# A change to a kernel

A Trainium2 kernel in raw Bass. Each change is traced through the code before it is run; then its result is given, and at the end why.

## The inputs

The reference program's inputs, by name, type and shape:

~~~text
x: float32 [4, 256, 128]
ctx_1024: float32 [4, 256, 128]
L0_attn_Wq: float32 [128, 128]
L0_attn_Wk: float32 [128, 128]
L0_attn_Wv: float32 [128, 128]
L0_attn_Wo: float32 [128, 128]
L0_xattn_W_kv: float32 [128, 256]
L0_xattn_W_q: float32 [128, 128]
L0_xattn_W_proj: float32 [128, 128]
L0_xattn_b_proj: float32 [128]
L0_ffn_gate_w: float32 [128, 8]
L0_ffn_w1: float32 [8, 128, 512]
L0_ffn_b1: float32 [8, 512]
L0_ffn_w2: float32 [8, 512, 128]
L0_ffn_b2: float32 [8, 128]
~~~

## The kernel

This version passes the check below. Parts that the changes do not touch are left out, as marked.

~~~python
from contextlib import ExitStack
import concourse.bass as bass
from concourse import mybir
ALU = mybir.AluOpType
ACT = mybir.ActivationFunctionType
AX_X = mybir.AxisListType.X
F32 = mybir.dt.float32
BF16 = mybir.dt.bfloat16
U32 = mybir.dt.uint32
NB, S, D = 4, 256, 128
P = 128
NT = S // P
NH, HD = 16, 8
NG, GH = 4, 4
NE, TOPK, FF = 8, 2, 512
NC = FF // P
NPART = 3
BLOCK = NPART * HD
ROWS = NPART * BLOCK
NFILL = NPART * NPART
MAXROW = ROWS
VW = 32
VC = HD + 1
SCALE = float(HD) ** -0.5
EPS = 1e-5
NHID = 4
UP_EARLY = 8
WARM = 16
MASKED = -2.0 ** 100
FFN_STEPS = ((-11, "u0"), (-10, "u1"), (-9, "u2"), (-8, "u3"), (-4, "u4"), (-3, "u5"), (-2, "u6"), (-1, "u7"),
             (1, "g0 g1"), (2, "d0 g2 d1"), (3, "d2 g3"), (4, "g4 g5 d3 d4"), (5, "s0 g6 g7 d5"), (6, "u8 d6"),
             (8, "d7 u9 d8"), (9, "s1 u10 d9 u11 d10 d11 s2"),
             (10, "u12 u13 d12 u14 d13 u15 d14 d15 s3"))
LAG = 11
NJOB = 2 * NB
GRP_UNITS = (3, 4)
def plan():
    extra = {}
    def put(half, *step):
        extra.setdefault(half, []).append(step)
    start = [("ln_stats", 0, 0), ("ln_apply", 0, 0), ("ln_turn", 0, 0), ("ln_stats", 0, 1), ("ln_apply", 0, 1),
             ("ln_stats", 0, 2), ("ln_stats", 0, 3), ("constants", 0, 0), ("qk_self", 0, 0), ("ln_turn", 0, 1),
             ("qk_cast", 0, 0), ("qk_self", 0, 1), ("ln_apply", 0, 2), ("ln_apply", 0, 3), ("stack_fill", 0, 0),
             ("stack_fill", 0, 1), ("keep_warm", 0, 0)]
    put(0, "ln_turn", 0, 2)
    put(1, "ln_turn", 0, 3)
    put(1, "qk_self", 0, 2)
    put(2, "ctx_turn", 1, 0)
    put(2, "v_self", 0, 0)
    put(3, "k_cross", 1, 0)
    put(3, "ctx_turn", 1, 1)
    put(4, "k_cross", 1, 1)
    put(4, "v_cross", 1, 0)
    put(5, "qk_self", 0, 3)
    put(5, "v_cross", 1, 1)
    put(6, "ctx_turn", 1, 2)
    put(7, "k_cross", 1, 2)
    put(7, "ctx_turn", 1, 3)
    put(8, "k_cross", 1, 3)
    put(9, "v_cross", 1, 2)
    put(10, "v_cross", 1, 3)
    for b, half in ((2, 7), (3, 12)):
        put(half, "stack_write", 0, b)
        put(half + 1, "stack_read", 0, b)
    for b in range(NB):
        put(16 + 3 * b, "k_split", 1, b)
        put(17 + 3 * b, "stack_write_k", 1, b)
    for b in range(1, NB):
        put(8 * b + 1, "v_self", 0, b)
    for j in range(NJOB):
        s, b = divmod(j, NB)
        n = 2 * NG * j
        put(n + 2 * NG, "max_rows", s, b)
        m = n + LAG + 10
        put(m, "o_turn", s, b)
        put(m + 1, "o_back", s, b)
        put(m + 2, "o_proj", s, b)
        put(m + 2, "ln_stats", s + 1, b)
        put(m + 3, "ln_apply", s + 1, b)
# ... lines 80 to 88 left out
    last = 2 * NG * NJOB + LAG
    for half, names in FFN_STEPS:
# ... lines 91 to 98 left out
    order = list(start)
    for half in range(last + 24):
        units = []
        for kind, m in (("scores_max", half), ("scores_exp", half - LAG)):
# ... lines 103 to 105 left out
                units += [(u - 2 * h, (kind, s, b, n % NG, u)) for u in range(2 * h, min(2 * h + 2, GRP_UNITS[s]))]
        order += [step for _, step in sorted(units, key=lambda unit: unit[0])]
        n, h = divmod(half - LAG - 2, 2)
        if 0 <= n < NJOB * NG:
            order.append(("values", *divmod(n // NG, NB), n % NG, h))
        order += extra.get(half, [])
    uses = {"ln_turn": 1, "qk_self": 1, "v_self": 1, "ctx_turn": 1, "k_cross": 1, "v_cross": 1, "q_cross": 1,
            "max_rows": 1, "o_turn": 2, "o_back": 1, "o_proj": 1, "route": 1}
    count, total, steps = [0, 0], 0, []
    a_unit = b_unit = 0
    norms = {}
    for kind, s, b, *g in order:
        misc = []
        first_qk = kind == "qk_self" and b < 2
        for _ in range(0 if first_qk else uses.get(kind, 0)):
            bank = total % 2
            count[bank] += 1
            misc.append((bank, count[bank]))
            total += 1
        st = dict(kind=kind, s=s, b=b, g=g[0] if g else 0, u=g[1] if len(g) > 1 else 0, misc=misc, unit=0,
                  norm=norms.get(kind, 0))
# ... lines 127 to 135 left out
def a_units_until(job):
    return sum(NG * GRP_UNITS[j // NB] for j in range(job + 1))
def b_units_until(group):
    return sum(GRP_UNITS[n // (NG * NB)] for n in range(group + 1))
def build(nc, x, ctx_in, w_self, w_cross, b_proj, rope, gate_w, w1_biases, w2, out):
    steps, a_total, b_total = plan()
    use = {(st["kind"], st["s"], st["b"]): st["misc"] for st in steps if st["misc"]}
    scratch = nc.dram_tensor("scratch", [2, NB, 2, NPART, P, S], BF16).ap()
    with ExitStack() as ctx:
        def sb(name, shape, dt=F32):
            return ctx.enter_context(nc.sbuf_tensor(name, shape, dt))
        def sem(name):
            return ctx.enter_context(nc.semaphore(name))
        def sems(name, n=NB):
            return [sem(f"{name}{i}") for i in range(n)]
        res = sb("res", [P, NB, NT, D])
        ctx_tok = sb("ctx_tok", [P, NB, NT, D])
        wQK = sb("wQK", [P, 2, D])
# ... lines 154 to 159 left out
        ident16 = sb("ident16", [P, P], BF16)
        mask16 = sb("mask16", [P, GH, P], BF16)
        mask16T = sb("mask16T", [P, GH, P], BF16)
        ones = sb("ones", [P, P])
        neg_half = sb("neg_half", [P, NT])
        euler = sb("euler", [P, NE])
# ... lines 166 to 169 left out
        xnT = sb("xnT", [P, NB, S])
        ctxT = sb("ctxT", [P, NB, S])
        rot = sb("rot", [P, 2, 2, 2, S])
        kc = sb("kc", [P, NB, S])
        hid = sb("hid", [P, NHID, NC, S])
        parts = hid[:, 0:3].rearrange("p n c t -> p (n c t)").bitcast(BF16).rearrange(
            "p (b w i t) -> p b w i t", b=NB, w=2, i=NPART)
        parts_ctx = sb("parts_ctx", [P, NB, NPART, S], BF16)
        stackQ = sb("stackQ", [MAXROW + 2, NB, NH, S], BF16)
        stackK = sb("stackK", [MAXROW + 2, NB, NH, S], BF16)
        ones16 = sb("ones16", [P, S], BF16)
        V = sb("V", [P, 2, NB, NT, NH, VC])
        negmax = sb("negmax", [P, NB, NH, NT])
        maxT = sb("maxT", [NT * NH, NB, 2, P], BF16)
        E = sb("E", [P, 3, GH, NT, S])
# ... lines 185 to 192 left out
        NW = 6
        w1s = sb("w1s", [P, NW, FF + NC])
        w2s = sb("w2s", [P, NW, NC, D])
        psA = ctx.enter_context(nc.psum_tensor("psA", [P, 2, 512], F32))
        psB = ctx.enter_context(nc.psum_tensor("psB", [P, 2, 512], F32))
        psV = ctx.enter_context(nc.psum_tensor("psV", [P, 2, 512], F32))
        psM = ctx.enter_context(nc.psum_tensor("psM", [P, 2, 512], F32))
        def up_bank(q):
            if q < UP_EARLY:
                return psA[:, q % 2]
            return (psA[:, 0], psA[:, 1], psB[:, 0], psB[:, 1])[(q - UP_EARLY) % 4]
        def sum_bank(b):
            return psV[:, b % 2]
        x_in, ctx_loaded = sems("x_in"), sem("ctx_loaded")
        wQK_in, wVO_in, wC_in, rope_in = sem("wQK_in"), sem("wVO_in"), sem("wC_in"), sem("rope_in")
        gate_in, bproj_in = sem("gate_in"), sem("bproj_in")
        ident_set, consts, v_init, v_zeroed = sem("ident_set"), sem("consts"), sem("v_init"), sem("v_zeroed")
        ones16_set, ones_in = sem("ones16_set"), sem("ones_in")
        misc_full, misc_taken = sems("misc_full", 2), sems("misc_taken", 2)
        var_ready, rstd_ready, xn_ready = sem("var_ready"), sem("rstd_ready"), sem("xn_ready")
        parts_k_self, parts_q_self = sems("parts_k_self"), sems("parts_q_self")
        scr_k_self, scr_q_self = sems("scr_k_self"), sems("scr_q_self")
        parts_k, parts_q, scr_k = sems("parts_k"), sems("parts_q"), sems("scr_k")
        rope_first, qk_full = sem("rope_first"), sem("qk_full")
        first_sum, first_rest = sem("first_sum"), sem("first_rest")
        q_in, k_in, maxrow_in = sems("q_in"), sems("k_in"), sems("maxrow_in")
        a_full, a_taken = sem("a_full"), sem("a_taken")
        b_full, b_taken = sem("b_full"), sem("b_taken")
# ... lines 221 to 224 left out
        b2_in, bias2_added = sems("b2_in"), sem("bias2_added")
        w1_in, w2_in, w2_scaled = sems("w1_in", NW), sems("w2_in", NW), sem("w2_scaled")
        up_full, gelu_done, down_done = sem("up_full"), sem("gelu_done"), sem("down_done")
        up_taken, y_taken = sem("up_taken"), sem("y_taken")
        stored = sem("stored")
        dve_own, pool_own = sem("dve_own"), sem("pool_own")
        block = ctx.enter_context(nc.Block())
        @block.sync
        def _(sp):
            for b in range(NB):
                sp.dma_start(res[:, b], x[b].rearrange("(t p) d -> p t d", p=P)).then_inc(x_in[b], 16)
                if b == 0:
                    sp.dma_start(wQK[:, :, :], w_self[:, 0:2, :]).then_inc(wQK_in, 16)
                    sp.dma_start(rope_sb[:, :, :], rope).then_inc(rope_in, 16)
            sp.dma_start(ctx_tok[:, :, :, :],
                         ctx_in.rearrange("b (t p) d -> p (b t) d", p=P)).then_inc(ctx_loaded, 16)
            sp.dma_start(wVO[:, :, :], w_self[:, 4:6, :]).then_inc(wVO_in, 16)
            sp.dma_start(wC[:, :, :], w_cross).then_inc(wC_in, 16)
            sp.dma_start(gate_sb[:, :], gate_w).then_inc(gate_in, 16)
            sp.dma_start(bproj[:, :], b_proj.partition_broadcast(P)).then_inc(bproj_in, 16)
            def write_parts(s, b, which, src, done):
                sp.dma_start(scratch[s, b, which].rearrange("i p t -> p i t"), src).then_inc(done, 16)
            def read_q(s, b):
                src = scratch[s, b, 0]
                thrice = bass.AP(src.tensor, src.offset, [[NH * S, NPART * HD], [0, NPART], [1, NH * S]])
                sp.dma_start(stackQ[0:ROWS, b], thrice).then_inc(q_in[b], 16)
            def fill_k(b, i, r, ready):
                sp.wait_ge(ready, r + 1)
                sp.dma_start(stackK[i * BLOCK + r:(i + 1) * BLOCK:NPART, b], parts[:, b, 1, r]).then_inc(k_in[b], 16)
            def fill_q(b, i, r, ready):
                sp.wait_ge(ready, i + 1)
                sp.dma_start(stackQ[i * BLOCK + r:(i + 1) * BLOCK:NPART, b], parts[:, b, 0, i]).then_inc(q_in[b], 16)
            def read_k(s, b):
                src = scratch[s, b, 1]
                by_part = bass.AP(src.tensor, src.offset, [[NH * S, HD], [P * S, NPART], [1, NH * S]])
                for i in range(NPART):
                    r = i * NPART * HD
                    sp.dma_start(stackK[r:r + NPART * HD, b], by_part).then_inc(k_in[b], 16)
            sp.wait_ge(ones16_set, 1)
            for i in range(2):
                half = ones16[i * P // 2:(i + 1) * P // 2, :]
                sp.dma_start(stackK[MAXROW + i:MAXROW + i + 1].rearrange("o b h t -> o (b h) t"),
                             half).then_inc(ones_in, 16)
            for st in steps:
                kind, s, b = st["kind"], st["s"], st["b"]
                if kind == "stack_fill" and s == 0:
                    for r in range(NPART):
                        for i in range(NPART):
                            fill_k(b, i, r, parts_k_self[b])
                if kind == "stack_fill" and (s == 1 or b > 0):
                    for i in range(NPART):
                        for r in range(NPART):
                            fill_q(b, i, r, parts_q[b] if s == 1 else parts_q_self[b])
                if kind == "stack_write" and s == 0:
                    sp.wait_ge(parts_k_self[b], NPART)
                    write_parts(0, b, 1, parts[:, b, 1], scr_k_self[b])
                    sp.wait_ge(parts_q_self[b], NPART)
                    write_parts(0, b, 0, parts[:, b, 0], scr_q_self[b])
                if kind == "stack_read" and s == 0:
                    sp.wait_ge(scr_k_self[b], 16)
                    read_k(s, b)
                    sp.wait_ge(scr_q_self[b], 16)
                    read_q(s, b)
                if kind == "stack_write_k":
                    sp.wait_ge(parts_k[b], NPART)
                    write_parts(s, b, 1, parts_ctx[:, b], scr_k[b])
                if kind == "stack_read_k":
                    sp.wait_ge(b_full, b_units_until(NG * (b + 1) - 1))
                    sp.wait_ge(scr_k[b], 16)
                    read_k(s, b)
                if kind == "max_rows":
                    sp.wait_ge(misc_taken[st["misc"][0][0]], st["misc"][0][1])
                    for i in range(2):
                        sp.dma_start(stackQ[MAXROW + i:MAXROW + i + 1, b].rearrange("o h (t q) -> o (h t) q", t=NT),
# ... lines 299 to 322 left out
        def _(pool):
            own = [0]
            def then(ins):
                own[0] += 1
                ins.then_inc(pool_own, 1)
                pool.wait_ge(pool_own, own[0])
            def split(src, dst, ready):
                pool.tensor_copy(dst[:, 0], src).then_inc(ready, 1)
                pool.wait_ge(ready, 1)
                then(pool.tensor_tensor(src, src, dst[:, 0], ALU.subtract))
                pool.tensor_copy(dst[:, 1], src).then_inc(ready, 1)
                pool.wait_ge(ready, 2)
                pool.tensor_tensor(dst[:, 2], src, dst[:, 1], ALU.subtract).then_inc(ready, 1)
            def constants():
                pool.memset(euler[:, :], 2.718281828459045).then_inc(consts, 1)
                then(pool.memset(ident16[:, :], 0.0))
                pool.affine_select(out=ident16[:, :], in_=ident16[:, :], compare_op=ALU.not_equal, fill=1.0, base=0,
                                   pattern=[[-1, P]], channel_multiplier=1).then_inc(consts, 1)
                for m, sign in ((mask16, 1), (mask16T, -1)):
                    then(pool.memset(m[:, :, :], 0.0))
                    pool.affine_select(out=m[:, :, :], in_=m[:, :, :], compare_op=ALU.is_ge, fill=MASKED, base=0,
                                       pattern=[[0, GH], [-sign, P]], channel_multiplier=sign).then_inc(consts, 1)
            then(pool.memset(neg_half[:, :], -0.5))
            then(pool.memset(ident[:, :], 0.0))
            pool.affine_select(out=ident[:, :], in_=ident[:, :], compare_op=ALU.not_equal, fill=1.0, base=0,
                               pattern=[[-1, P]], channel_multiplier=1).then_inc(ident_set, 1)
            pool.memset(ones16[:, :], 1.0).then_inc(ones16_set, 1)
            pool.memset(V[:, :, :, :, :, HD:VC].rearrange("p w b t h o -> p (w b t) (h o)"), 1.0).then_inc(v_init, 1)
            pool.memset(ones[:, :], 1.0).then_inc(consts, 1)
            def rsqrt_var(n, b):
                pool.wait_ge(var_ready, n + 1)
                then(pool.tensor_scalar(rstd[:, b, :], mv[:, b, :, 1], EPS, None, ALU.add))
                pool.tensor_tensor(rstd[:, b, :], rstd[:, b, :], neg_half[:, :], ALU.pow).then_inc(rstd_ready, 1)
                pool.wait_ge(rstd_ready, n + 1)
            for st in steps:
                kind, s, b, g, misc = st["kind"], st["s"], st["b"], st["g"], st["misc"]
                if kind == "ln_stats":
                    rsqrt_var(st["norm"], b)
                if kind == "constants":
                    constants()
                if kind == "qk_self" and b >= 2:
                    for bank, k in misc:
                        pool.wait_ge(misc_taken[bank], k)
                    for w, ready in ((1, parts_k_self[b]), (0, parts_q_self[b])):
                        cs, sn = rot[:, b % 2, 0, w], rot[:, b % 2, 1, w]
                        then(pool.tensor_tensor(cs, cs, sn, ALU.add))
                        split(cs, parts[:, b, w], ready)
                if kind == "q_cross":
                    if b == 0:
# ... lines 372 to 376 left out
                if kind == "k_split":
                    for bank, k in use[("k_cross", s, b)]:
                        pool.wait_ge(misc_taken[bank], k)
                    split(kc[:, b], parts_ctx[:, b], parts_k[b])
                if kind == "route":
                    bank, k = misc[0]
                    pool.wait_ge(misc_taken[bank], k)
                    pool.tensor_tensor(small[:, b, 1, 0:1], euler[:, 0:1], small[:, b, 0, 0:1],
                                       ALU.pow).then_inc(probs_ready, 1)
# ... lines 386 to 394 left out
        def _(dve):
            own = [0]
            def then(ins):
                own[0] += 1
                ins.then_inc(dve_own, 1)
                dve.wait_ge(dve_own, own[0])
            def split(src, dst, ready):
                dve.tensor_copy(dst[:, 0], src).then_inc(ready, 1)
                dve.wait_ge(ready, 1)
                then(dve.tensor_tensor(src, src, dst[:, 0], ALU.subtract))
                dve.tensor_copy(dst[:, 1], src).then_inc(ready, 1)
                dve.wait_ge(ready, 2)
                dve.tensor_tensor(dst[:, 2], src, dst[:, 1], ALU.subtract).then_inc(ready, 1)
            def rope_terms(bank, out, sem_done):
                h = P // 2
                raw = bank.rearrange("p (w t) -> p w t", w=2)
                cos = rope_sb[:, 0:1, :].to_broadcast([P, 2, S])
                dve.tensor_tensor(out[:, 0], raw, cos, ALU.mult)
                dve.tensor_tensor(out[0:h, 1], raw[h:P], rope_sb[0:h, 1:2, :].to_broadcast([h, 2, S]), ALU.mult)
                dve.tensor_tensor(out[h:P, 1], raw[0:h], rope_sb[h:P, 1:2, :].to_broadcast([h, 2, S]),
                                  ALU.mult).then_inc(sem_done, 1)
            dve.memset(psV[:, :, :], 0.0).then_inc(v_zeroed, 1)
            for st in steps:
# ... lines 418 to 429 left out
                if kind == "ln_apply":
                    dve.wait_ge(rstd_ready, st["norm"] + 1)
                    for t in range(NT):
                        last = dve.tensor_scalar(xn[:, b, t, :], res[:, b, t, :], mv[:, b, t, 0:1], rstd[:, b, t:t + 1],
                                                 ALU.subtract, ALU.mult)
                    last.then_inc(xn_ready, 1)
                if kind == "qk_self":
                    if b < 2:
                        if b == 0:
                            dve.wait_ge(rope_in, 16)
                        dve.wait_ge(qk_full, b + 1)
                        rope_terms(psB[:, b], rot[:, b], rope_first)
                        dve.wait_ge(rope_first, b + 1)
                        if b == 0:
                            both = ((1, parts_k_self[b]), (0, parts_q_self[b]))
                            for w, ready in both:
                                dve.tensor_tensor(rot[:, b, 0, w], rot[:, b, 0, w], rot[:, b, 1, w],
                                                  ALU.add).then_inc(first_sum, 1)
# ... lines 448 to 456 left out
                                                  ALU.subtract).then_inc(ready, 1)
                            continue
                        for w, ready in ((1, parts_k_self[b]), (0, parts_q_self[b])):
                            cs = rot[:, b, 0, w]
                            then(dve.tensor_tensor(cs, cs, rot[:, b, 1, w], ALU.add))
                            split(cs, parts[:, b, w], ready)
                    else:
                        bank, k = misc[0]
                        dve.wait_ge(misc_full[bank], k)
                        dve.wait_ge(parts_q_self[b - 2], NPART)
                        rope_terms(psM[:, bank], rot[:, b % 2], misc_taken[bank])
                if kind == "q_cross":
                    bank, k = misc[0]
                    dve.wait_ge(misc_full[bank], k)
                    qq, dst = rot[:, b % 2, 0, 0], parts[:, b, 0]
                    dve.tensor_copy(dst[:, 0], psM[:, bank, 0:S]).then_inc(parts_q[b], 1)
                    dve.wait_ge(parts_q[b], 1)
                    dve.tensor_tensor(qq, psM[:, bank, 0:S], dst[:, 0], ALU.subtract).then_inc(misc_taken[bank], 1)
                    dve.wait_ge(misc_taken[bank], k)
                    dve.tensor_copy(dst[:, 1], qq).then_inc(parts_q[b], 1)
                    dve.wait_ge(parts_q[b], 2)
                    dve.tensor_tensor(dst[:, 2], qq, dst[:, 1], ALU.subtract).then_inc(parts_q[b], 1)
                if kind == "scores_max":
                    u, bank = st["u"], unit % 2
                    dve.wait_ge(a_full, unit + 1)
                    if s == 0 and u == 0:
                        h, nh, t = g * GH, GH, 0
# ... lines 484 to 518 left out
                if kind == "route":
# ... lines 520 to 522 left out
                    then(dve.max(v[:, 4], psM[:, bank, 0:NE]))
                    dve.max_index(top_i[:, b, :], v[:, 4], psM[:, bank, 0:NE]).then_inc(chosen, 1)
                    dve.tensor_tensor(v[:, 0, 0:1], v[:, 4, 1:2], v[:, 4, 0:1], ALU.subtract).then_inc(misc_taken[bank], 1)
                if kind == "route_pick":
                    v = small[:, b]
# ... lines 528 to 536 left out
                                      ALU.mult).then_inc(w2_scaled, 1)
                if kind == "moe_up" and 2 * (b * TOPK + s) + g < UP_EARLY:
                    n = b * TOPK + s
                    q = 2 * n + g
                    if q == 0:
                        for i in range(NB):
                            dve.wait_ge(q_in[i], (16 * NFILL if i < 2 else 16) + 16 * NFILL)
                    dve.wait_ge(up_full, q + 1)
                    dve.tensor_copy(hid[:, n % NHID, 2 * g:2 * g + 2, :],
                                    up_bank(q).rearrange("p (c t) -> p c t", c=2)).then_inc(up_taken, 1)
                if kind == "moe_out":
                    dve.wait_ge(down_done, 2 * TOPK * (b + 1))
                    dve.wait_ge(bias2_added, b + 1)
# ... lines 550 to 552 left out
        def _(act):
            for st in steps:
                kind, s, b, g, misc, unit = st["kind"], st["s"], st["b"], st["g"], st["misc"], st["unit"]
                job = s * NB + b
                if kind == "ln_turn":
                    bank, k = misc[0]
                    act.wait_ge(misc_full[bank], k)
                    if s < 2:
                        act.activation(xnT[:, b, :], psM[:, bank, 0:S], ACT.Copy).then_inc(misc_taken[bank], 1)
                    else:
                        act.activation(xnT[:, b, :], psM[:, bank, 0:S], ACT.Copy,
                                       accum_out=seqsum[:, b, 0:1]).then_inc(misc_taken[bank], 1)
                if kind == "qk_cast":
                    for n, done in enumerate((first_sum, first_rest)):
                        for m, (w, ready) in enumerate(((1, parts_k_self[b]), (0, parts_q_self[b]))):
                            act.wait_ge(done, m + 1)
                            act.activation(parts[:, b, w, n], rot[:, b, 0, w], ACT.Copy).then_inc(ready, 1)
                if kind == "stack_fill" and s == 0 and b == 0:
                    for i in range(NPART):
                        for r in range(NPART):
                            act.wait_ge(parts_q_self[b], i + 1)
                            act.dma_start(stackQ[i * BLOCK + r:(i + 1) * BLOCK:NPART, b],
                                          parts[:, b, 0, i]).then_inc(q_in[b], 16)
                if kind == "ctx_turn":
                    bank, k = misc[0]
                    act.wait_ge(misc_full[bank], k)
                    act.activation(ctxT[:, b, :], psM[:, bank, 0:S], ACT.Copy).then_inc(misc_taken[bank], 1)
                if kind in ("v_self", "v_cross"):
                    bank, k = misc[0]
                    act.wait_ge(misc_full[bank], k)
                    act.activation(V[:, s, b, :, :, 0:HD],
                                   psM[:, bank, 0:S].rearrange("p (t h d) -> p t h d", t=NT, h=NH),
                                   ACT.Copy).then_inc(misc_taken[bank], 1)
                if kind == "k_cross":
                    bank, k = misc[0]
                    act.wait_ge(misc_full[bank], k)
                    act.activation(kc[:, b], psM[:, bank, 0:S], ACT.Copy).then_inc(misc_taken[bank], 1)
                if kind == "scores_exp":
                    grp = job * NG + g
                    u, bank = st["u"], unit % 2
                    if grp >= 3 and u == 0:
                        act.wait_ge(v_full, grp - 2)
                    act.wait_ge(b_full, unit + 1)
                    if s == 0 and u < 2:
# ... lines 597 to 631 left out
        def _(pe):
            def misc_free(bank, k):
                if k > 1:
                    pe.wait_ge(misc_taken[bank], k - 1)
            def taken(kind, s, b):
                for bank, k in use[(kind, s, b)]:
                    pe.wait_ge(misc_taken[bank], k)
            def turn(src, bank):
                for t in range(NT):
                    last = pe.transpose(psM[:, bank, t * P:(t + 1) * P], src[:, t, :], ident[:, :])
                return last
            for st in steps:
# ... lines 644 to 648 left out
                if kind == "ln_turn":
                    if s == 0 and b == 0:
                        pe.wait_ge(ident_set, 1)
                    pe.wait_ge(xn_ready, st["norm"] + 1)
                    turn(xn[:, b], bank).then_inc(misc_full[bank], 1)
                if kind == "qk_self":
                    if b == 0:
                        pe.wait_ge(wQK_in, 16)
                    taken("ln_turn", 0, b)
                    dst, full = (psB[:, b], qk_full) if b < 2 else (psM[:, bank], misc_full[bank])
                    for w in range(2):
                        last = pe.matmul(dst[:, w * S:(w + 1) * S], wQK[:, w, :], xnT[:, b, :], start=True, stop=True)
                    last.then_inc(full, 1)
                if kind == "v_self":
                    if b == 0:
                        pe.wait_ge(wVO_in, 16)
                    for t in range(NT):
                        last = pe.matmul(psM[:, bank, t * P:(t + 1) * P], xnT[:, b, t * P:(t + 1) * P], wVO[:, 0, :],
                                         start=True, stop=True)
                    last.then_inc(misc_full[bank], 1)
                if kind == "ctx_turn":
                    if b == 0:
                        pe.wait_ge(ctx_loaded, 16)
                    turn(ctx_tok[:, b], bank).then_inc(misc_full[bank], 1)
                if kind == "k_cross":
                    if b == 0:
                        pe.wait_ge(wC_in, 16)
                    taken("ctx_turn", 1, b)
                    pe.matmul(psM[:, bank, 0:S], wC[:, 1, :], ctxT[:, b, :], start=True,
                              stop=True).then_inc(misc_full[bank], 1)
                if kind == "v_cross":
                    for t in range(NT):
                        last = pe.matmul(psM[:, bank, t * P:(t + 1) * P], ctxT[:, b, t * P:(t + 1) * P], wC[:, 2, :],
                                         start=True, stop=True)
                    last.then_inc(misc_full[bank], 1)
                if kind == "q_cross":
                    taken("ln_turn", 1, b)
                    pe.matmul(psM[:, bank, 0:S], wC[:, 0, :], xnT[:, b, :], start=True,
                              stop=True).then_inc(misc_full[bank], 1)
                if kind == "keep_warm":
                    pe.wait_ge(consts, 5)
                    pe.wait_ge(parts_q_self[b], NPART)
                    for _ in range(WARM):
                        pe.matmul(psA[:, 0], ident16[:, :], mask16[:, :, :].rearrange("p h k -> p (h k)"), start=True,
                                  stop=True)
                if kind == "scores_max":
                    u, bank = st["u"], unit % 2
                    if g == 0 and u == 0:
                        own_fills = 16 * NFILL if b < 2 else 16
                        pe.wait_ge(q_in[b], own_fills + 16 * NFILL * s)
                        own_fills = 16 * NFILL if b < 2 else 16 * NPART
                        pe.wait_ge(k_in[b], own_fills + 16 * NPART * s)
                    if unit >= 2:
                        pe.wait_ge(a_taken, unit - 1)
                    if s == 0 and u == 0:
                        heads, t, keys = range(g * GH, (g + 1) * GH), 0, P
                    elif s == 0:
                        heads, t, keys = range(g * GH + 2 * (u - 1), g * GH + 2 * u), 1, S
# ... lines 707 to 717 left out
                if kind == "max_rows":
                    pe.wait_ge(a_taken, a_units_until(job))
                    pe.transpose(psM[0:NT * NH, bank, 0:P], negmax[:, b], ident[:, :]).then_inc(misc_full[bank], 1)
                if kind == "scores_exp":
                    u, bank = st["u"], unit % 2
                    if g == 0 and u == 0:
                        pe.wait_ge(maxrow_in[b], 32 * (s + 1))
                    if unit >= 2:
                        pe.wait_ge(b_taken, unit - 1)
                    if s == 0 and u < 2:
                        heads, t, q0 = range(g * GH + 2 * u, g * GH + 2 * u + 2), 0, 0
                    elif s == 0:
                        heads, t, q0 = range(g * GH, (g + 1) * GH), 1, P
                    else:
                        heads, t, q0 = range(g * GH + 2 * (u % 2), g * GH + 2 * (u % 2) + 2), u // 2, 0
                    n = S - q0
                    if unit == 0:
                        pe.wait_ge(ones_in, 32)
                    for i, h in enumerate(heads):
                        last = pe.matmul(psB[:, bank, i * n:(i + 1) * n], stackK[:, b, h, t * P:(t + 1) * P],
                                         stackQ[:, b, h, q0:S], start=(s == 1 or i == 0), stop=(s == 1),
                                         skip_group_check=True)
                    if s == 0:
                        blocks = psB[:, bank].rearrange("p (h q) -> p h q", h=len(heads))[:, :, 0:P]
                        last = pe.matmul(blocks, ident16[:, :], mask16T[:, 0:len(heads), :], start=False, stop=True,
# ... lines 743 to 823 left out
def kernel(x, ctx_1024, L0_attn_Wq, L0_attn_Wk, L0_attn_Wv, L0_attn_Wo, L0_xattn_W_kv, L0_xattn_W_q,
# ... lines 825 to 839 left out
    sign = np.where(np.arange(HD) < HD // 2, -1.0, 1.0).astype(np.float32)[:, None]
    rope = np.stack([np.repeat(np.cos(angle), NH, axis=0), np.repeat(np.sin(angle) * sign, NH, axis=0)], axis=1)
# ... lines 842 to 851 left out
    args = [nc.dram_tensor(k, v.shape, mybir.dt.from_np(v.dtype), kind="ExternalInput").ap() for k, v in arrays.items()]
    out = nc.dram_tensor("out_dram", (NB, S, D), F32, kind="ExternalOutput").ap()
# ... lines 854 to 857 left out
~~~

## The check

Each version is built for the chip and then run in the instruction-level simulator with its race detector on. The run must end, and the outputs must be finite and agree with the reference within bounds. A version can fail by a data race, a semaphore race, a deadlock, NaN or inf, wrong values, a read of memory that it has not written, or a refusal by the build. The simulator fills memory that was never written with NaN and refuses most reads of bytes that still belong to an earlier tile.

## Change 1, to the kernel above

~~~diff
--- before.py
+++ after.py
@@ -25,7 +25,7 @@
 EPS = 1e-5
 NHID = 4
 UP_EARLY = 8
-WARM = 16
+WARM = 10
 MASKED = -2.0 ** 100
 FFN_STEPS = ((-11, "u0"), (-10, "u1"), (-9, "u2"), (-8, "u3"), (-4, "u4"), (-3, "u5"), (-2, "u6"), (-1, "u7"),
              (1, "g0 g1"), (2, "d0 g2 d1"), (3, "d2 g3"), (4, "g4 g5 d3 d4"), (5, "s0 g6 g7 d5"), (6, "u8 d6"),
@@ -38,27 +38,32 @@
     extra = {}
     def put(half, *step):
         extra.setdefault(half, []).append(step)
-    start = [("ln_stats", 0, 0), ("ln_apply", 0, 0), ("ln_turn", 0, 0), ("ln_stats", 0, 1), ("ln_apply", 0, 1),
-             ("ln_stats", 0, 2), ("ln_stats", 0, 3), ("constants", 0, 0), ("qk_self", 0, 0), ("ln_turn", 0, 1),
-             ("qk_cast", 0, 0), ("qk_self", 0, 1), ("ln_apply", 0, 2), ("ln_apply", 0, 3), ("stack_fill", 0, 0),
-             ("stack_fill", 0, 1), ("keep_warm", 0, 0)]
+    start = [("ln_stats", 0, 0), ("constants", 0, 0), ("ln_apply", 0, 0), ("ln_turn", 0, 0), ("ln_stats", 0, 1),
+             ("constants", 0, 1), ("ln_apply", 0, 1), ("ln_stats", 0, 2), ("ln_stats", 0, 3), ("qk_self", 0, 0),
+             ("ln_turn", 0, 1), ("qk_cast", 0, 0), ("qk_self", 0, 1), ("stack_put", 0, 0), ("ctx_turn", 1, 0),
+             ("ctx_turn", 1, 1), ("keep_warm", 0, 0), ("stack_fill", 0, 0), ("stack_get", 0, 0), ("k_cross", 1, 0),
+             ("v_cross", 1, 0), ("keep_warm", 0, 1), ("stack_put", 0, 1), ("stack_fill", 0, 1), ("stack_get", 0, 1),
+             ("ln_apply", 0, 2)]
     put(0, "ln_turn", 0, 2)
-    put(1, "ln_turn", 0, 3)
-    put(1, "qk_self", 0, 2)
-    put(2, "ctx_turn", 1, 0)
-    put(2, "v_self", 0, 0)
-    put(3, "k_cross", 1, 0)
-    put(3, "ctx_turn", 1, 1)
+    put(1, "ln_apply", 0, 3)
+    put(1, "v_self", 0, 0)
+    put(2, "qk_self", 0, 2)
+    put(3, "rope", 0, 2)
+    put(3, "ln_turn", 0, 3)
     put(4, "k_cross", 1, 1)
-    put(4, "v_cross", 1, 0)
     put(5, "qk_self", 0, 3)
-    put(5, "v_cross", 1, 1)
-    put(6, "ctx_turn", 1, 2)
-    put(7, "k_cross", 1, 2)
-    put(7, "ctx_turn", 1, 3)
-    put(8, "k_cross", 1, 3)
-    put(9, "v_cross", 1, 2)
-    put(10, "v_cross", 1, 3)
+    put(6, "v_cross", 1, 1)
+    put(7, "ctx_turn", 1, 2)
+    put(7, "max_rows", 0, 0)
+    put(8, "rope", 0, 3)
+    put(9, "k_cross", 1, 2)
+    put(9, "ctx_turn", 1, 3)
+    put(10, "v_cross", 1, 2)
+    put(12, "k_cross", 1, 3)
+    put(13, "v_cross", 1, 3)
+    put(9, "stack_write", 0, 2)
+    put(10, "stack_read", 0, 2)
+    put(14, "stack_write", 0, 3)
     for b, half in ((2, 7), (3, 12)):
         put(half, "stack_write", 0, b)
         put(half + 1, "stack_read", 0, b)
@@ -70,7 +75,10 @@
     for j in range(NJOB):
         s, b = divmod(j, NB)
         n = 2 * NG * j
-        put(n + 2 * NG, "max_rows", s, b)
+        if j > 0:
+            put(n + 2 * NG, "max_rows", s, b)
+        if j == 1:
+            put(n + 2 * NG + 1, "stack_read", 0, 3)
         m = n + LAG + 10
         put(m, "o_turn", s, b)
         put(m + 1, "o_back", s, b)
@@ -109,15 +117,14 @@
         if 0 <= n < NJOB * NG:
             order.append(("values", *divmod(n // NG, NB), n % NG, h))
         order += extra.get(half, [])
-    uses = {"ln_turn": 1, "qk_self": 1, "v_self": 1, "ctx_turn": 1, "k_cross": 1, "v_cross": 1, "q_cross": 1,
+    uses = {"ln_turn": 1, "v_self": 1, "ctx_turn": 1, "k_cross": 1, "v_cross": 1, "q_cross": 1,
             "max_rows": 1, "o_turn": 2, "o_back": 1, "o_proj": 1, "route": 1}
     count, total, steps = [0, 0], 0, []
     a_unit = b_unit = 0
     norms = {}
     for kind, s, b, *g in order:
         misc = []
-        first_qk = kind == "qk_self" and b < 2
-        for _ in range(0 if first_qk else uses.get(kind, 0)):
+        for _ in range(uses.get(kind, 0)):
             bank = total % 2
             count[bank] += 1
             misc.append((bank, count[bank]))
@@ -197,6 +204,10 @@
         psB = ctx.enter_context(nc.psum_tensor("psB", [P, 2, 512], F32))
         psV = ctx.enter_context(nc.psum_tensor("psV", [P, 2, 512], F32))
         psM = ctx.enter_context(nc.psum_tensor("psM", [P, 2, 512], F32))
+        def own_q(b):
+            return 32 if b == 0 else 16
+        def own_k(b):
+            return 16 * NFILL if b < 2 else 16 * NPART
         def up_bank(q):
             if q < UP_EARLY:
                 return psA[:, q % 2]
@@ -211,7 +222,7 @@
         misc_full, misc_taken = sems("misc_full", 2), sems("misc_taken", 2)
         var_ready, rstd_ready, xn_ready = sem("var_ready"), sem("rstd_ready"), sem("xn_ready")
         parts_k_self, parts_q_self = sems("parts_k_self"), sems("parts_q_self")
-        scr_k_self, scr_q_self = sems("scr_k_self"), sems("scr_q_self")
+        scr_k_self, scr_q_self, scr_q_rest = sems("scr_k_self"), sems("scr_q_self"), sem("scr_q_rest")
         parts_k, parts_q, scr_k = sems("parts_k"), sems("parts_q"), sems("scr_k")
         rope_first, qk_full = sem("rope_first"), sem("qk_full")
         first_sum, first_rest = sem("first_sum"), sem("first_rest")
@@ -228,6 +239,9 @@
         up_taken, y_taken = sem("up_taken"), sem("y_taken")
         stored = sem("stored")
         dve_own, pool_own = sem("dve_own"), sem("pool_own")
+        def thrice(s, b, i, n):
+            src = scratch[s, b, 0, i:i + n]
+            return bass.AP(src.tensor, src.offset, [[NH * S, n * HD], [0, NPART], [1, NH * S]])
         block = ctx.enter_context(nc.Block())
         @block.sync
         def _(sp):
@@ -245,9 +259,7 @@
             def write_parts(s, b, which, src, done):
                 sp.dma_start(scratch[s, b, which].rearrange("i p t -> p i t"), src).then_inc(done, 16)
             def read_q(s, b):
-                src = scratch[s, b, 0]
-                thrice = bass.AP(src.tensor, src.offset, [[NH * S, NPART * HD], [0, NPART], [1, NH * S]])
-                sp.dma_start(stackQ[0:ROWS, b], thrice).then_inc(q_in[b], 16)
+                sp.dma_start(stackQ[0:ROWS, b], thrice(s, b, 0, NPART)).then_inc(q_in[b], 16)
             def fill_k(b, i, r, ready):
                 sp.wait_ge(ready, r + 1)
                 sp.dma_start(stackK[i * BLOCK + r:(i + 1) * BLOCK:NPART, b], parts[:, b, 1, r]).then_inc(k_in[b], 16)
@@ -271,10 +283,13 @@
                     for r in range(NPART):
                         for i in range(NPART):
                             fill_k(b, i, r, parts_k_self[b])
-                if kind == "stack_fill" and (s == 1 or b > 0):
+                if kind == "stack_fill" and s == 1:
                     for i in range(NPART):
                         for r in range(NPART):
-                            fill_q(b, i, r, parts_q[b] if s == 1 else parts_q_self[b])
+                            fill_q(b, i, r, parts_q[b])
+                if kind == "stack_get" and b == 1:
+                    sp.wait_ge(scr_q_self[b], 16)
+                    read_q(s, b)
                 if kind == "stack_write" and s == 0:
                     sp.wait_ge(parts_k_self[b], NPART)
                     write_parts(0, b, 1, parts[:, b, 1], scr_k_self[b])
@@ -333,15 +348,9 @@
                 pool.tensor_copy(dst[:, 1], src).then_inc(ready, 1)
                 pool.wait_ge(ready, 2)
                 pool.tensor_tensor(dst[:, 2], src, dst[:, 1], ALU.subtract).then_inc(ready, 1)
-            def constants():
-                pool.memset(euler[:, :], 2.718281828459045).then_inc(consts, 1)
-                then(pool.memset(ident16[:, :], 0.0))
-                pool.affine_select(out=ident16[:, :], in_=ident16[:, :], compare_op=ALU.not_equal, fill=1.0, base=0,
-                                   pattern=[[-1, P]], channel_multiplier=1).then_inc(consts, 1)
-                for m, sign in ((mask16, 1), (mask16T, -1)):
-                    then(pool.memset(m[:, :, :], 0.0))
-                    pool.affine_select(out=m[:, :, :], in_=m[:, :, :], compare_op=ALU.is_ge, fill=MASKED, base=0,
-                                       pattern=[[0, GH], [-sign, P]], channel_multiplier=sign).then_inc(consts, 1)
+            def causal(m, sign):
+                pool.affine_select(out=m[:, :, :], in_=m[:, :, :], compare_op=ALU.is_ge, fill=MASKED, base=0,
+                                   pattern=[[0, GH], [-sign, P]], channel_multiplier=sign).then_inc(consts, 1)
             then(pool.memset(neg_half[:, :], -0.5))
             then(pool.memset(ident[:, :], 0.0))
             pool.affine_select(out=ident[:, :], in_=ident[:, :], compare_op=ALU.not_equal, fill=1.0, base=0,
@@ -349,6 +358,9 @@
             pool.memset(ones16[:, :], 1.0).then_inc(ones16_set, 1)
             pool.memset(V[:, :, :, :, :, HD:VC].rearrange("p w b t h o -> p (w b t) (h o)"), 1.0).then_inc(v_init, 1)
             pool.memset(ones[:, :], 1.0).then_inc(consts, 1)
+            pool.memset(euler[:, :], 2.718281828459045).then_inc(consts, 1)
+            pool.memset(ident16[:, :], 0.0)
+            then(pool.memset(mask16[:, :, :], 0.0))
             def rsqrt_var(n, b):
                 pool.wait_ge(var_ready, n + 1)
                 then(pool.tensor_scalar(rstd[:, b, :], mv[:, b, :, 1], EPS, None, ALU.add))
@@ -358,11 +370,15 @@
                 kind, s, b, g, misc = st["kind"], st["s"], st["b"], st["g"], st["misc"]
                 if kind == "ln_stats":
                     rsqrt_var(st["norm"], b)
-                if kind == "constants":
-                    constants()
-                if kind == "qk_self" and b >= 2:
-                    for bank, k in misc:
-                        pool.wait_ge(misc_taken[bank], k)
+                if kind == "constants" and b == 0:
+                    pool.affine_select(out=ident16[:, :], in_=ident16[:, :], compare_op=ALU.not_equal, fill=1.0, base=0,
+                                       pattern=[[-1, P]], channel_multiplier=1).then_inc(consts, 1)
+                    causal(mask16, 1)
+                if kind == "constants" and b == 1:
+                    then(pool.memset(mask16T[:, :, :], 0.0))
+                    causal(mask16T, -1)
+                if kind == "rope":
+                    pool.wait_ge(rope_first, b + 1)
                     for w, ready in ((1, parts_k_self[b]), (0, parts_q_self[b])):
                         cs, sn = rot[:, b % 2, 0, w], rot[:, b % 2, 1, w]
                         then(pool.tensor_tensor(cs, cs, sn, ALU.add))
@@ -433,12 +449,14 @@
                         last = dve.tensor_scalar(xn[:, b, t, :], res[:, b, t, :], mv[:, b, t, 0:1], rstd[:, b, t:t + 1],
                                                  ALU.subtract, ALU.mult)
                     last.then_inc(xn_ready, 1)
-                if kind == "qk_self":
+                if kind == "rope" or (kind == "qk_self" and b < 2):
+                    if b == 0:
+                        dve.wait_ge(rope_in, 16)
+                    dve.wait_ge(qk_full, b + 1)
+                    if b >= 2:
+                        dve.wait_ge(parts_q_self[b - 2], NPART)
+                    rope_terms(psB[:, b % 2], rot[:, b % 2], rope_first)
                     if b < 2:
-                        if b == 0:
-                            dve.wait_ge(rope_in, 16)
-                        dve.wait_ge(qk_full, b + 1)
-                        rope_terms(psB[:, b], rot[:, b], rope_first)
                         dve.wait_ge(rope_first, b + 1)
                         if b == 0:
                             both = ((1, parts_k_self[b]), (0, parts_q_self[b]))
@@ -460,11 +478,6 @@
                             cs = rot[:, b, 0, w]
                             then(dve.tensor_tensor(cs, cs, rot[:, b, 1, w], ALU.add))
                             split(cs, parts[:, b, w], ready)
-                    else:
-                        bank, k = misc[0]
-                        dve.wait_ge(misc_full[bank], k)
-                        dve.wait_ge(parts_q_self[b - 2], NPART)
-                        rope_terms(psM[:, bank], rot[:, b % 2], misc_taken[bank])
                 if kind == "q_cross":
                     bank, k = misc[0]
                     dve.wait_ge(misc_full[bank], k)
@@ -540,7 +553,7 @@
                     q = 2 * n + g
                     if q == 0:
                         for i in range(NB):
-                            dve.wait_ge(q_in[i], (16 * NFILL if i < 2 else 16) + 16 * NFILL)
+                            dve.wait_ge(q_in[i], own_q(i) + 16 * NFILL)
                     dve.wait_ge(up_full, q + 1)
                     dve.tensor_copy(hid[:, n % NHID, 2 * g:2 * g + 2, :],
                                     up_bank(q).rearrange("p (c t) -> p c t", c=2)).then_inc(up_taken, 1)
@@ -567,12 +580,21 @@
                         for m, (w, ready) in enumerate(((1, parts_k_self[b]), (0, parts_q_self[b]))):
                             act.wait_ge(done, m + 1)
                             act.activation(parts[:, b, w, n], rot[:, b, 0, w], ACT.Copy).then_inc(ready, 1)
-                if kind == "stack_fill" and s == 0 and b == 0:
-                    for i in range(NPART):
-                        for r in range(NPART):
-                            act.wait_ge(parts_q_self[b], i + 1)
-                            act.dma_start(stackQ[i * BLOCK + r:(i + 1) * BLOCK:NPART, b],
-                                          parts[:, b, 0, i]).then_inc(q_in[b], 16)
+                if kind == "stack_put" and b == 0:
+                    act.wait_ge(parts_q_self[b], 2)
+                    act.dma_start(scratch[0, b, 0, 0:2].rearrange("i p t -> p i t"),
+                                  parts[:, b, 0, 0:2]).then_inc(scr_q_self[b], 16)
+                    act.wait_ge(parts_q_self[b], NPART)
+                    act.dma_start(scratch[0, b, 0, 2], parts[:, b, 0, 2]).then_inc(scr_q_rest, 16)
+                if kind == "stack_put" and b == 1:
+                    act.wait_ge(parts_q_self[b], NPART)
+                    act.dma_start(scratch[0, b, 0].rearrange("i p t -> p i t"),
+                                  parts[:, b, 0]).then_inc(scr_q_self[b], 16)
+                if kind == "stack_get" and b == 0:
+                    act.wait_ge(scr_q_self[b], 16)
+                    act.dma_start(stackQ[0:2 * BLOCK, b], thrice(0, b, 0, 2)).then_inc(q_in[b], 16)
+                    act.wait_ge(scr_q_rest, 16)
+                    act.dma_start(stackQ[2 * BLOCK:ROWS, b], thrice(0, b, 2, 1)).then_inc(q_in[b], 16)
                 if kind == "ctx_turn":
                     bank, k = misc[0]
                     act.wait_ge(misc_full[bank], k)
@@ -655,10 +677,12 @@
                     if b == 0:
                         pe.wait_ge(wQK_in, 16)
                     taken("ln_turn", 0, b)
-                    dst, full = (psB[:, b], qk_full) if b < 2 else (psM[:, bank], misc_full[bank])
+                    if b >= 2:
+                        pe.wait_ge(rope_first, b - 1)
                     for w in range(2):
-                        last = pe.matmul(dst[:, w * S:(w + 1) * S], wQK[:, w, :], xnT[:, b, :], start=True, stop=True)
-                    last.then_inc(full, 1)
+                        last = pe.matmul(psB[:, b % 2, w * S:(w + 1) * S], wQK[:, w, :], xnT[:, b, :], start=True,
+                                         stop=True)
+                    last.then_inc(qk_full, 1)
                 if kind == "v_self":
                     if b == 0:
                         pe.wait_ge(wVO_in, 16)
@@ -686,18 +710,15 @@
                     pe.matmul(psM[:, bank, 0:S], wC[:, 0, :], xnT[:, b, :], start=True,
                               stop=True).then_inc(misc_full[bank], 1)
                 if kind == "keep_warm":
-                    pe.wait_ge(consts, 5)
-                    pe.wait_ge(parts_q_self[b], NPART)
+                    pe.wait_ge(consts, 4)
                     for _ in range(WARM):
                         pe.matmul(psA[:, 0], ident16[:, :], mask16[:, :, :].rearrange("p h k -> p (h k)"), start=True,
                                   stop=True)
                 if kind == "scores_max":
                     u, bank = st["u"], unit % 2
                     if g == 0 and u == 0:
-                        own_fills = 16 * NFILL if b < 2 else 16
-                        pe.wait_ge(q_in[b], own_fills + 16 * NFILL * s)
-                        own_fills = 16 * NFILL if b < 2 else 16 * NPART
-                        pe.wait_ge(k_in[b], own_fills + 16 * NPART * s)
+                        pe.wait_ge(q_in[b], own_q(b) + 16 * NFILL * s)
+                        pe.wait_ge(k_in[b], own_k(b) + 16 * NPART * s)
                     if unit >= 2:
                         pe.wait_ge(a_taken, unit - 1)
                     if s == 0 and u == 0:
@@ -733,6 +754,9 @@
                     n = S - q0
                     if unit == 0:
                         pe.wait_ge(ones_in, 32)
+                        pe.wait_ge(consts, 5)
+                    if unit < 2:
+                        pe.wait_ge(rope_first, unit + 3)
                     for i, h in enumerate(heads):
                         last = pe.matmul(psB[:, bank, i * n:(i + 1) * n], stackK[:, b, h, t * P:(t + 1) * P],
                                          stackQ[:, b, h, q0:S], start=(s == 1 or i == 0), stop=(s == 1),
~~~

### Trace

1. The diff, hunk by hunk.
- `WARM` 16 to 10: fewer warm-up matmuls into psA bank 0.
- `start` and the `put` lines: reordered; new kinds `stack_put`, `stack_get`, `rope`; new `stack_write` (0,2) at 9, `stack_read` (0,2) at 10, `stack_write` (0,3) at 14. The loop over `((2, 7), (3, 12))` is an unchanged context line.
- `max_rows` (0,0) moves from half 8 to 7; `stack_read` (0,3) is added at j == 1.
- `uses` loses `qk_self`: it takes no psM bank.
- `own_q`, `own_k`, `thrice`, `scr_q_rest` are new.
- SP: b = 1 Q fill becomes scratch plus `read_q`; ACT does b = 0 in two pieces.
- Pool: constants split; `rope` waits on `rope_first`.
- DVE: all ropes read psB.
- PE: `qk_self` into psB with `rope_first` waits; `keep_warm` waits `consts` 4; `scores_exp` waits `consts` 5 and `rope_first`.

2. Constants. Pool increments `consts` in order: `ones` 1, `euler` 2, `ident16` 3, `mask16` 4, `mask16T` 5. Is `ident16` zeroed before its select? Its memset has no wait of its own, but `then(pool.memset(mask16...))` follows and waits for completion. Each Q7 core serves its instructions in order, so completion of the mask memset on all cores follows the `ident16` memset. `keep_warm` reads `ident16` and `mask16` at 4. `mask16T` is read after `if unit == 0: ... pe.wait_ge(consts, 5)`. Closed.

3. psB reuse. `qk_self` b = 2 writes bank 0 after `pe.wait_ge(rope_first, b - 1)` = 1, the DVE's finished read for b = 0; b = 3 waits 2 for bank 1. DVE `rope` b = 2 waits `qk_full` 3, b = 3 waits 4. Then `scores_exp` unit 0 waits `rope_first` 3 before bank 0, and unit 1 waits 4 before bank 1. `rope` (0,3) sits at half 8, while the first exp unit is at half 11, so PE has already issued both `qk_self` steps (2 and 5). No cycle, and the bank is free.

4. rot reuse. DVE waits `parts_q_self[b - 2]` at NPART before overwriting `rot[:, b % 2]`. For b = 0 the Q parts are the last readers in each loop; for b = 1 the K split precedes the Q split on the same DVE. Pool starts its adds at `rope_first >= b + 1`. Ordered.

5. Q fill for b = 0 and 1. ACT writes parts 0 and 1 to scratch after `parts_q_self[0]` reaches 2, and part 2 after 3; the reads wait `scr_q_self[0] >= 16` and `scr_q_rest >= 16`. Rows: `2 * BLOCK` = 48 for n = 2, i.e. 16 * 3 rows; 48 to 72 for the last. `own_q(0)` = 32 matches two DMAs. For b = 1: one write, one `read_q`, 16, and `own_q(1)` = 16. Waits of 32 + 144 at s = 1 follow. K for b < 2 is nine fills of 16 = 144. Counts agree.

6. `max_rows` (0,0) at half 7. Group 3 of job 0 has units u = 0, 1 at half 6 and u = 2 at half 7; units come before extras in a half, so the 12 units of `a_units_until(0)` precede it. No deadlock here.

7. Batches 2 and 3. How many times is each stacked? The retained loop gives `stack_write` (0,2) at 7, `stack_read` (0,2) at 8, `stack_write` (0,3) at 12, `stack_read` (0,3) at 13. The new lines give (0,2) write at 9 and read at 10, (0,3) write at 14, and read at n + 2 * NG + 1 = 8 + 8 + 1 = 17. Each batch is therefore written twice and read twice. Nothing printed in SP's handlers deduplicates steps.

8. SP's run for b = 2.
- Half 7: waits `parts_k_self[2] >= 3`, writes `scratch[0,2,1]`; waits `parts_q_self[2] >= 3`, writes `scratch[0,2,0]`.
- Half 8: waits `scr_k_self[2] >= 16`, issues three reads of `scratch[0,2,1]` into stackK, each +16 on `k_in[2]`; waits `scr_q_self[2] >= 16`, reads `scratch[0,2,0]` into stackQ, +16 on `q_in[2]`.
- Half 9: both parts waits already hold, so SP at once issues a write to `scratch[0,2,1]` and one to `scratch[0,2,0]`.

Does anything order the half 9 writes after the half 8 reads? Their completion is told only by `k_in[2]` and `q_in[2]`, and SP waits on neither between these steps. The Trainium skill's DMA page says two DMAs through the same engine are not ordered and only the completion semaphore gives order. The DRAM write meets an unordered DRAM read: a data race on every schedule.

9. Half 10 extends it. `sp.wait_ge(scr_k_self[b], 16)` is already met by the first write, so the second reads are unordered with the second write. The second `read_k` and `read_q` also write stackK and stackQ rows that the first reads may still be filling. Their totals reach `k_in[2]` = 96 and `q_in[2]` = 32, while PE waits for only `own_k(2)` = 48 and `own_q(2)` = 16. Increments of the later DMAs can meet those waits, and PE can read rows still being rewritten. Batch 3 repeats this at 12, 13, 14 and 17. At s = 1 the `q_in` wait of 16 + 144 can likewise pass one fill short.

10. Ranking. The bytes written twice are equal, so wrong values are unlikely to be the first sign. The semaphore ambiguity of step 9 comes later than the scratch write of half 9. The partly omitted lines of `plan` are not printed as removing steps; the remaining hunks closed. The forecast is a failure by data race, first on scratch for batch 2, with a semaphore race as the runner-up.

Verdict before the run: it fails with a data race (chance of passing: 4 in 100).

### Result

The version failed with a data race.

~~~text
RaceCondition: Single-core race (core 0)
WRITE(scratch) without proper synchronization with prior op READ(scratch) that updates k_in2 to 48, but this WRITE only waited on k_in2 >= 0. Both are SDMA packets (numbered per (queue, engine) ring, over the whole run, in the order their producers registered them): prior is packets on HWDGE queue of SP (qSPDynamicHW) engines 0,1,2,3,4,5,6,7 (#38 on engine 0); current is packets on HWDGE queue of SP (qSPDynamicHW) engines 0,1,2,3,4,5,6,7,8,9,10,11,12,13,14,15 (#40 on engine 0): the two DMAs spray these bytes over their engines differently (or the simulator does not know which engine moves whic [cut]
Prior Instruction I-114 :  SP DMACopy out=[dt.bfloat16@stackK_set+794624:[[16384, 24], [1, 1], [1, 4096]]] in=[dt.bfloat16@scratch_set+491520:[[4096, 8], [32768, 3], [1, 4096]]] queue=qSPDynamicHW mode=Copy oob_is_err=True cce_op=AluOpType.bypass single_packet=False ant_dge_precooked=False  update:S[k_in2]+=16
Current Instruction I-118 :  SP DMACopy wait:S[parts_k_self2]>=3 out=[dt.bfloat16@scratch_set+491520:[[256, 128], [32768, 3], [1, 256]]] in=[dt.bfloat16@hid_set+3840:[[8192, 128], [256, 3], [1, 256]]] queue=qSPDynamicHW mode=Copy oob_is_err=True cce_op=AluOpType.bypass single_packet=False ant_dge_precooked=True  update:S[scr_k_self2]+=16
~~~

## Trying a fix

Steps 7 and 8 found it: I-114, the half 8 `read_k` that brings `k_in2` to 48, is unordered with I-118, the half 9 rewrite at scratch offset 491520. The retained `((2, 7), (3, 12))` loop must go; batch 3's duplicates go too, while the new schedule stays.

~~~diff
--- before.py
+++ after.py
@@ -65,7 +65,4 @@
     put(10, "stack_read", 0, 2)
     put(14, "stack_write", 0, 3)
-    for b, half in ((2, 7), (3, 12)):
-        put(half, "stack_write", 0, b)
-        put(half + 1, "stack_read", 0, b)
     for b in range(NB):
         put(16 + 3 * b, "k_split", 1, b)
~~~

Batch 2 is then written at half 9 and read at 10, batch 3 at 14 and 17, ahead of their first scores at 16 and 24. Each stack gets 48 on `k_in` and 16 on `q_in`, as `own_k` and `own_q` expect. The remaining risk is a second fault behind the first, in the moved psM steps, the psB reuse or the split Pool constants; the trace's checks of the last two hold. Chance of passing: 88 in 100.

The patched version passed the check.

The run confirms the repair in the simulator; the patched version was not run on a chip. It cures the fault: batches 2 and 3 are each written and read once, and no wait is added. It gives up the earlier entries at halves 7, 8, 12 and 13, which the change's own entries replace. The batch 3 duplicates went in the same patch, so no run tested them alone.

## Why change 1 failed

The write and the read are spread over different sets of engines, and nothing orders DMAs across engines; within one ring a later write does come after an earlier read. The Trainium skill's DMA page leaves the completion semaphore to order such a pair. Before the change the loop was the one source of these entries, so batches 2 and 3 each had one write and one read.

On a chip this pair rewrites equal bytes, so it alone spoils nothing. The doubled counts could harm: the extra reads bring `k_in[2]` to 96, just what PE waits for at s = 1 (48 + 48), so cross K need not have landed. Whether PE gets there early is not run.

The trace in hindsight. The forecast was right. Steps 7 and 8 decided it: counting every `put` for batches 2 and 3, then asking what orders the half 9 write after the half 8 reads.

Step 1 is false on the warm-up: `start` now holds two `keep_warm` steps, so 2 * 10 = 20 matmuls stand in place of 16, not fewer; the forecast does not rest on it. Step 8 puts its rule too broadly: in one ring a later write comes after an earlier read, and the race stands because the two DMAs are spread over different engines. Step 4 leans on the partly omitted b = 0 branch of DVE, and step 10 on omitted lines of `plan`; for the latter the message shows that the second write really is issued. Step 10 also says that the remaining hunks closed, though no step traces the psM banks of the moved steps; only the pass of the patched version speaks for them.

Step 9's recounts hold: `k_in[2]` 96, `q_in[2]` 32 against waits of 48 and 16, and at s = 1 a `q_in[2]` total of 176 against a wait of 160. It left out that 96 also equals the s = 1 wait on `k_in[2]`. Its second fault has no source in the patched version, where each batch is stacked once; the semaphore fault itself was not run.

To carry over. When a schedule is rewritten by adding step entries, list every entry per step kind and batch, including those from unchanged loops, and check that a repeated DMA write is ordered after the earlier reads of its bytes. Where the two do not move those bytes in one ring, a wait on the completion semaphore of the reads, made by the issuing engine or by one that it has since waited for, gives that order.
